# Re-timing of the attention stage in the hand-written timetable: value projections issued earlier, softmax and masking steps respaced, and the following layers shifted to match

A Trainium2 kernel in Tile, reviewed for correctness before it was run.

## The reference

~~~python
import numpy as np
import jax
import jax.numpy as jnp
def _softmax(x, axis=-1):
    return jax.nn.softmax(x, axis=axis)
def _gelu(x):
    return jax.nn.gelu(x, approximate=True)
def _silu(x):
    return jax.nn.silu(x)
def _sigmoid(x):
    return jax.nn.sigmoid(x)
def _layernorm(x, axis=-1, eps=1e-5):
    m = jnp.mean(x, axis=axis, keepdims=True)
    v = jnp.var(x, axis=axis, keepdims=True)
    return (x - m) / jnp.sqrt(v + eps)
def _scatter_add(tgt, idx, src, axis=0):
    return tgt.at[idx].add(src)
def _segment_sum(src, seg, n):
    return jax.ops.segment_sum(src, seg, n)
kernel_name = 'mk_adj_seq_d2_adj_256_1d97db'
def setup_inputs(seed: int = 0):
    np.random.seed(seed)
    _w = jnp.asarray
    def _rec_inputs():
        import jax
        import jax.numpy as jnp
        _gk = jax.random.key(seed)
        x = -0.0005207 + 1.001 * jax.random.normal(jax.random.fold_in(_gk, 1), (64, 256, 256), jnp.float32)
        _a = jax.random.bernoulli(jax.random.fold_in(_gk, 2), 0.015625, (64, 256, 256))
        _a = jnp.logical_or(_a, jnp.swapaxes(_a, -1, -2))
        _a = jnp.logical_or(_a, jnp.eye(256, dtype=bool))
        adj = _a.astype(jnp.int32)
        return x, adj
    x, adj = _rec_inputs()
    def _L0_gnn_setup():
        import jax, jax.numpy as jnp
        import numpy as np
        B, N, D = (8, 1024, 256)
        H = 8
        DH = D // H
        R = 4
        FF = 1024
        EPS = 1e-05
        def _lin(k, fan_in, shape):
            return jax.random.normal(k, shape, jnp.float32) * (1.0 / np.sqrt(fan_in))
        def _ln(x, g, b):
            m = x.mean(-1, keepdims=True)
            v = ((x - m) ** 2).mean(-1, keepdims=True)
            return (x - m) * jax.lax.rsqrt(v + EPS) * g + b
        key = jax.random.key(seed)
        ks = jax.random.split(key, 16)
        src = jax.random.normal(ks[0], (B, N, D), jnp.float32)
        adj_matrix = jax.random.randint(ks[1], (B, N, N), 0, 5, dtype=jnp.int32)
        Wq = _lin(ks[2], D, (D, D))
        bq = jnp.zeros((D,), jnp.float32)
        Wk = _lin(ks[3], D, (D, D))
        bk = jnp.zeros((D,), jnp.float32)
        Wv = _lin(ks[4], D, (R, D, D))
        bv = jnp.zeros((R, D), jnp.float32)
        Wo = _lin(ks[5], D, (D, D))
        bo = jnp.zeros((D,), jnp.float32)
        W1 = _lin(ks[6], D, (D, FF))
        b1 = jnp.zeros((FF,), jnp.float32)
        W2 = _lin(ks[7], FF, (FF, D))
        b2 = jnp.zeros((D,), jnp.float32)
        g1 = jnp.ones((D,), jnp.float32)
        beta1 = jnp.zeros((D,), jnp.float32)
        g2 = jnp.ones((D,), jnp.float32)
        beta2 = jnp.zeros((D,), jnp.float32)
        return dict(src=src, adj_matrix=adj_matrix, Wq=Wq, bq=bq, Wk=Wk, bk=bk, Wv=Wv, bv=bv, Wo=Wo, bo=bo, W1=W1, b1=b1, W2=W2, b2=b2, g1=g1, beta1=beta1, g2=g2, beta2=beta2)
    _L0_gnn_all = _L0_gnn_setup()
    _L0_gnn_in = {k: v for k, v in _L0_gnn_all.items() if k in ('Wq', 'bq', 'Wk', 'bk', 'Wv', 'bv', 'Wo', 'bo', 'W1', 'b1', 'W2', 'b2', 'g1', 'beta1', 'g2', 'beta2', )}
    del _L0_gnn_all
    def _L1_gnn_setup():
        import jax, jax.numpy as jnp
        import numpy as np
        ALPHA = 0.2
        NEG = -9000000000000000.0
        EPS = 1e-05
        def _gat(h, adj, W, a, out_features):
            Wh = jnp.matmul(h, W)
            Wh1 = jnp.matmul(Wh, a[:out_features])
            Wh2 = jnp.matmul(Wh, a[out_features:])
            e = Wh1 + jnp.swapaxes(Wh2, 1, 2)
            e = jax.nn.leaky_relu(e, negative_slope=ALPHA)
            scores = jnp.where(adj > 0, e, NEG)
            att = jax.nn.softmax(scores, axis=1)
            return jnp.matmul(att, Wh)
        def _layernorm(x, g, b):
            mu = jnp.mean(x, axis=-1, keepdims=True)
            var = jnp.var(x, axis=-1, keepdims=True)
            return (x - mu) * jax.lax.rsqrt(var + EPS) * g + b
        key = jax.random.key(seed)
        ks = jax.random.split(key, 8)
        B, N, F, H = (2, 4096, 256, 1024)
        x = jax.random.normal(ks[0], (B, N, F), dtype=jnp.float32)
        adj = jax.random.randint(ks[1], (B, N, N), 0, 2, dtype=jnp.int32)
        def xavier(k, shape):
            fan_in, fan_out = (shape[0], shape[1])
            lim = np.sqrt(6.0 / (fan_in + fan_out))
            return jax.random.uniform(k, shape, jnp.float32, -lim, lim)
        return {'x': x, 'adj': adj, 'W1': xavier(ks[2], (F, F)), 'a1': xavier(ks[3], (2 * F, 1)), 'W2': xavier(ks[4], (F, F)), 'a2': xavier(ks[5], (2 * F, 1)), 'w_ff1': xavier(ks[6], (F, H)), 'b_ff1': jnp.zeros((H,), jnp.float32), 'w_ff2': xavier(ks[7], (H, F)), 'b_ff2': jnp.zeros((F,), jnp.float32), 'g_ln1': jnp.ones((F,), jnp.float32), 'b_ln1': jnp.zeros((F,), jnp.float32), 'g_ln2': jnp.ones((F,), jnp.float32), 'b_ln2': jnp.zeros((F,), jnp.float32)}
    _L1_gnn_all = _L1_gnn_setup()
    _L1_gnn_in = {k: v for k, v in _L1_gnn_all.items() if k in ('W1', 'a1', 'W2', 'a2', 'w_ff1', 'b_ff1', 'w_ff2', 'b_ff2', 'g_ln1', 'b_ln1', 'g_ln2', 'b_ln2', )}
    del _L1_gnn_all
    return {
        "x": x,
        "adj": adj,
        "L0_gnn_Wq": _L0_gnn_in["Wq"],
        "L0_gnn_bq": _L0_gnn_in["bq"],
        "L0_gnn_Wk": _L0_gnn_in["Wk"],
        "L0_gnn_bk": _L0_gnn_in["bk"],
        "L0_gnn_Wv": _L0_gnn_in["Wv"],
        "L0_gnn_bv": _L0_gnn_in["bv"],
        "L0_gnn_Wo": _L0_gnn_in["Wo"],
        "L0_gnn_bo": _L0_gnn_in["bo"],
        "L0_gnn_W1": _L0_gnn_in["W1"],
        "L0_gnn_b1": _L0_gnn_in["b1"],
        "L0_gnn_W2": _L0_gnn_in["W2"],
        "L0_gnn_b2": _L0_gnn_in["b2"],
        "L0_gnn_g1": _L0_gnn_in["g1"],
        "L0_gnn_beta1": _L0_gnn_in["beta1"],
        "L0_gnn_g2": _L0_gnn_in["g2"],
        "L0_gnn_beta2": _L0_gnn_in["beta2"],
        "L1_gnn_W1": _L1_gnn_in["W1"],
        "L1_gnn_a1": _L1_gnn_in["a1"],
        "L1_gnn_W2": _L1_gnn_in["W2"],
        "L1_gnn_a2": _L1_gnn_in["a2"],
        "L1_gnn_w_ff1": _L1_gnn_in["w_ff1"],
        "L1_gnn_b_ff1": _L1_gnn_in["b_ff1"],
        "L1_gnn_w_ff2": _L1_gnn_in["w_ff2"],
        "L1_gnn_b_ff2": _L1_gnn_in["b_ff2"],
        "L1_gnn_g_ln1": _L1_gnn_in["g_ln1"],
        "L1_gnn_b_ln1": _L1_gnn_in["b_ln1"],
        "L1_gnn_g_ln2": _L1_gnn_in["g_ln2"],
        "L1_gnn_b_ln2": _L1_gnn_in["b_ln2"],
    }
def reference(x, adj, L0_gnn_Wq, L0_gnn_bq, L0_gnn_Wk, L0_gnn_bk, L0_gnn_Wv, L0_gnn_bv, L0_gnn_Wo, L0_gnn_bo, L0_gnn_W1, L0_gnn_b1, L0_gnn_W2, L0_gnn_b2, L0_gnn_g1, L0_gnn_beta1, L0_gnn_g2, L0_gnn_beta2, L1_gnn_W1, L1_gnn_a1, L1_gnn_W2, L1_gnn_a2, L1_gnn_w_ff1, L1_gnn_b_ff1, L1_gnn_w_ff2, L1_gnn_b_ff2, L1_gnn_g_ln1, L1_gnn_b_ln1, L1_gnn_g_ln2, L1_gnn_b_ln2):
    import jax
    import jax.numpy as jnp
    def _L0_gnn_ref(src, adj_matrix, Wq, bq, Wk, bk, Wv, bv, Wo, bo, W1, b1, W2, b2, g1, beta1, g2, beta2):
        import jax, jax.numpy as jnp
        import numpy as np
        B, N, D = (8, 1024, 256)
        H = 8
        DH = D // H
        R = 4
        FF = 1024
        EPS = 1e-05
        def _lin(k, fan_in, shape):
            return jax.random.normal(k, shape, jnp.float32) * (1.0 / np.sqrt(fan_in))
        def _ln(x, g, b):
            m = x.mean(-1, keepdims=True)
            v = ((x - m) ** 2).mean(-1, keepdims=True)
            return (x - m) * jax.lax.rsqrt(v + EPS) * g + b
        Bb, Nn, Dm = src.shape
        h, dh = (H, Dm // H)
        q = (src @ Wq + bq).reshape(Bb, Nn, h, dh).transpose(0, 2, 1, 3)
        k = (src @ Wk + bk).reshape(Bb, Nn, h, dh).transpose(0, 2, 1, 3)
        scores = jnp.einsum('bhid,bhjd->bhij', q, k) / np.sqrt(dh)
        attn = jax.nn.softmax(scores, axis=-1)
        out = jnp.zeros_like(q)
        for r in range(Wv.shape[0]):
            v_r = (src @ Wv[r] + bv[r]).reshape(Bb, Nn, h, dh).transpose(0, 2, 1, 3)
            mask = (adj_matrix == r)[:, None]
            out = out + jnp.einsum('bhij,bhjd->bhid', attn * mask, v_r)
        attn_out = out.transpose(0, 2, 1, 3).reshape(Bb, Nn, Dm) @ Wo + bo
        x = _ln(src + attn_out, g1, beta1)
        ff = jax.nn.gelu(x @ W1 + b1, approximate=False) @ W2 + b2
        return _ln(x + ff, g2, beta2)
    def _L1_gnn_ref(x, adj, W1, a1, W2, a2, w_ff1, b_ff1, w_ff2, b_ff2, g_ln1, b_ln1, g_ln2, b_ln2):
        import jax, jax.numpy as jnp
        import numpy as np
        ALPHA = 0.2
        NEG = -9000000000000000.0
        EPS = 1e-05
        def _gat(h, adj, W, a, out_features):
            Wh = jnp.matmul(h, W)
            Wh1 = jnp.matmul(Wh, a[:out_features])
            Wh2 = jnp.matmul(Wh, a[out_features:])
            e = Wh1 + jnp.swapaxes(Wh2, 1, 2)
            e = jax.nn.leaky_relu(e, negative_slope=ALPHA)
            scores = jnp.where(adj > 0, e, NEG)
            att = jax.nn.softmax(scores, axis=1)
            return jnp.matmul(att, Wh)
        def _layernorm(x, g, b):
            mu = jnp.mean(x, axis=-1, keepdims=True)
            var = jnp.var(x, axis=-1, keepdims=True)
            return (x - mu) * jax.lax.rsqrt(var + EPS) * g + b
        Fout = W1.shape[1]
        residual = x
        h = _gat(x, adj, W1, a1, Fout)
        h = _gat(h, adj, W2, a2, W2.shape[1])
        h = _layernorm(residual + h, g_ln1, b_ln1)
        residual2 = h
        ff = jnp.matmul(jax.nn.relu(jnp.matmul(h, w_ff1) + b_ff1), w_ff2) + b_ff2
        return _layernorm(residual2 + ff, g_ln2, b_ln2)
    x = _L0_gnn_ref(x, adj, L0_gnn_Wq, L0_gnn_bq, L0_gnn_Wk, L0_gnn_bk, L0_gnn_Wv, L0_gnn_bv, L0_gnn_Wo, L0_gnn_bo, L0_gnn_W1, L0_gnn_b1, L0_gnn_W2, L0_gnn_b2, L0_gnn_g1, L0_gnn_beta1, L0_gnn_g2, L0_gnn_beta2)
    x = _L1_gnn_ref(x, adj, L1_gnn_W1, L1_gnn_a1, L1_gnn_W2, L1_gnn_a2, L1_gnn_w_ff1, L1_gnn_b_ff1, L1_gnn_w_ff2, L1_gnn_b_ff2, L1_gnn_g_ln1, L1_gnn_b_ln1, L1_gnn_g_ln2, L1_gnn_b_ln2)
    return x
~~~

## The kernel before

This version passed the check below.

~~~python
import math
from contextlib import ExitStack
import concourse.bass as bass
import concourse.tile as tile
from concourse import mybir
from concourse.masks import make_identity
from concourse._compat import with_exitstack
F32 = mybir.dt.float32
I32 = mybir.dt.int32
U8 = mybir.dt.uint8
BF16 = mybir.dt.bfloat16
AF = mybir.ActivationFunctionType
ALU = mybir.AluOpType
AX = mybir.AxisListType
P = 128
EPS = 1e-5
ALPHA = 0.2
NEG = -9000000000000000.0
def _row(ap, n):
    return bass.AP(tensor=ap.tensor, offset=ap.offset, ap=[[0, P], [1, n]])
def _col(ap, n):
    return bass.AP(tensor=ap.tensor, offset=ap.offset, ap=[[1, P], [P, n // P]])
@with_exitstack
def kernel_body(
    ctx: ExitStack,
    tc: tile.TileContext,
    x, adj,
    Wq, bq, Wk, bk, Wv, bv, Wo, bo, W1, b1, W2, b2, g1, beta1, g2, beta2,
    gW1, ga1, gW2, ga2, w_ff1, b_ff1, w_ff2, b_ff2, g_ln1, b_ln1, g_ln2, b_ln2,
    out,
):
    nc = tc.nc
    B, N, D = x.shape
    R = Wv.shape[0]
    FF = W1.shape[1]
    H = 8
    DH = D // H
    KD = D // P
    KF = FF // P
    C = N // P
    HQ = P // DH
    EX = D + 4
    PERIOD = 60.0
    assert (N, D, R, FF, DH, C, HQ) == (256, 256, 4, 1024, 32, 2, 4)
    const = ctx.enter_context(tc.tile_pool(name="const", bufs=1))
    fp = ctx.enter_context(tc.tile_pool(name="front", bufs=2))
    ap = ctx.enter_context(tc.tile_pool(name="attn", bufs=2))
    bp = ctx.enter_context(tc.tile_pool(name="dense", bufs=2))
    small = ctx.enter_context(tc.tile_pool(name="small", bufs=6))
    ps_mm = ctx.enter_context(tc.tile_pool(name="ps_mm", bufs=3, space=bass.MemoryType.PSUM))
    ps_s = ctx.enter_context(tc.tile_pool(name="ps_s", bufs=1, space=bass.MemoryType.PSUM))
    ps_o = ctx.enter_context(tc.tile_pool(name="ps_o", bufs=1, space=bass.MemoryType.PSUM))
    def mm_tile(shape, name, dt=F32):
        return ps_mm.tile(shape, dt, tag="mm", name=name)
    def bc(t, shape):
        return t[:, None, :].to_broadcast(shape)
    ident = const.tile([P, P], F32, name="ident")
    make_identity(nc, ident)
    ident_h = const.tile([P, P], BF16, name="ident_h")
    nc.vector.tensor_copy(ident_h, ident)
    nhalf = const.tile([P, 2], F32, name="nhalf")
    nc.vector.memset(nhalf, -0.5)
    negc = const.tile([P, 1], F32, name="negc")
    nc.vector.memset(negc, NEG)
    def weight(w, name):
        k, n = w.shape[0] // P, w.shape[1]
        t = const.tile([P, k, n], F32, name=name)
        nc.scalar.dma_start(t, w.rearrange("(k p) n -> p k n", p=P))
        return t
    def rowvec(v, n, name):
        t = const.tile([P, n], F32, name=name)
        nc.scalar.dma_start(t, _row(v, n))
        return t
    def colvec(v, n, name):
        t = const.tile([P, n // P], F32, name=name)
        nc.scalar.dma_start(t, _col(v, n))
        return t
    def load_front(g):
        xin = fp.tile([P, C, D], F32, tag="xin", name=f"xin{g}")
        nc.sync.dma_start(xin, x[g].rearrange("(c p) d -> p c d", p=P))
        adi = fp.tile([P, C, N], I32, tag="adi", name=f"adi{g}")
        nc.sync.dma_start(adi, adj[g].rearrange("(c p) d -> p c d", p=P))
        return xin, adi
    loaded = {0: load_front(0)}
    wq, wk = weight(Wq, "wq"), weight(Wk, "wk")
    bq_c, bk_c = colvec(bq, D, "bq_c"), colvec(bk, D, "bk_c")
    scale = 1.0 / math.sqrt(DH)
    bqs_c = const.tile([P, KD], F32, name="bqs_c")
    nc.vector.tensor_scalar(bqs_c, bq_c, scale, None, op0=ALU.mult)
    wv = const.tile([P, KD, KD, R, P], F32, name="wv")
    for k in range(KD):
        for m in range(KD):
            nc.scalar.dma_start(
                wv[:, k, m], Wv[:, k * P:(k + 1) * P, m * P:(m + 1) * P].rearrange("r p n -> p r n"))
    bv_r = const.tile([P, KD, R, P], F32, name="bv_r")
    for m in range(KD):
        nc.scalar.dma_start(
            bv_r[:, m], bass.AP(tensor=bv.tensor, offset=bv.offset + m * P, ap=[[0, P], [D, R], [1, P]]))
    wo, bo_r = weight(Wo, "wo"), rowvec(bo, D, "bo_r")
    g1_r, be1_r = rowvec(g1, D, "g1_r"), rowvec(beta1, D, "be1_r")
    w1, b1_c = weight(W1, "w1"), colvec(b1, FF, "b1_c")
    w2, b2_r = weight(W2, "w2"), rowvec(b2, D, "b2_r")
    g2_r, be2_r = rowvec(g2, D, "g2_r"), rowvec(beta2, D, "be2_r")
    gw1 = bp.tile([P, KD, D], F32, tag="sT", name="gw1", bufs=3)
    nc.scalar.dma_start(gw1, gW1.rearrange("(k p) n -> p k n", p=P))
    gx = const.tile([P, KD, EX], F32, name="gx")
    nc.scalar.dma_start(gx[:, :, :D], gW2.rearrange("(k p) n -> p k n", p=P))
    a2c = const.tile([P, KD, 2], F32, name="a2c")
    for a, t, first in ((ga2, a2c, 0), (ga1, gx, D + 2)):
        for i, half in enumerate((1, 0)):
            nc.scalar.dma_start(
                t[:, :, first + i:first + i + 1],
                bass.AP(tensor=a.tensor, offset=a.offset + half * D, ap=[[1, P], [P, KD], [1, 1]]),
            )
    gext = const.tile([P, KD, EX], F32, name="gext")
    gl1_r, bl1_r = rowvec(g_ln1, D, "gl1_r"), rowvec(b_ln1, D, "bl1_r")
    f1, bf1_c = weight(w_ff1, "f1"), colvec(b_ff1, FF, "bf1_c")
    f2, bf2_r = weight(w_ff2, "f2"), rowvec(b_ff2, D, "bf2_r")
    gl2_r, bl2_r = rowvec(g_ln2, D, "gl2_r"), rowvec(b_ln2, D, "bl2_r")
    def gat_weights():
        def transposed(w, name):
            pt = mm_tile([P, KD, D], f"{name}_ps")
            for k in range(KD):
                for f in range(KD):
                    nc.tensor.transpose(pt[:, f, k * P:(k + 1) * P], w[:, k, f * P:(f + 1) * P], ident)
            t = bp.tile([P, KD, D], F32, tag="sT", name=name, bufs=3)
            nc.vector.tensor_copy(t, pt)
            return t
        w2T = transposed(gx, "gw2T")
        pu = mm_tile([P, KD, 2], "gu_ps")
        for k in range(KD):
            for f in range(KD):
                nc.tensor.matmul(pu[:, k, :], w2T[:, f, k * P:(k + 1) * P], a2c[:, f, :],
                                 start=(f == 0), stop=(f == KD - 1))
        nc.vector.tensor_copy(gx[:, :, D:D + 2], pu)
        w1T = transposed(gw1, "gw1T")
        for k in range(KD):
            p = mm_tile([P, EX], f"gext_ps{k}")
            for f in range(KD):
                nc.tensor.matmul(p, w1T[:, f, k * P:(k + 1) * P], gx[:, f, :],
                                 start=(f == 0), stop=(f == KD - 1))
            nc.vector.tensor_copy(gext[:, k, :], p)
    plan = []
    def at(t, f, *args):
        plan.append((t, len(plan), f, args))
    def by_feature(src, name, pool, tag, bufs):
        t = pool.tile([P, KD, N], F32, tag=tag, name=name, bufs=bufs)
        p = mm_tile([P, KD, N], f"{name}_ps")
        for k in range(KD):
            for c in range(C):
                nc.tensor.transpose(p[:, k, c * P:(c + 1) * P], src[:, c, k * P:(k + 1) * P], ident)
        nc.scalar.copy(t, p)
        return t
    class Norm:
        def __init__(self, gain, shift, name):
            self.gain, self.shift, self.name = gain, shift, name
        def stats(self, y):
            self.y, name = y, self.name
            st = small.tile([P, C, 6], F32, tag="st", name=f"st_{name}")
            self.mv = small.tile([P, C, 2], F32, tag="mv", name=f"mv_{name}")
            for c in range(C):
                nc.vector.bn_stats(st[:, c, :], y[:, c, :])
                nc.vector.bn_aggr(self.mv[:, c, :], st[:, c, :])
            self.ve = small.tile([P, C], F32, tag="ve", name=f"ve_{name}")
            nc.vector.tensor_scalar(self.ve, self.mv[:, :, 1], EPS, None, op0=ALU.add)
        def root(self):
            self.rs = small.tile([P, C], F32, tag="rs", name=f"rs_{self.name}")
            nc.gpsimd.tensor_tensor(self.rs, self.ve, nhalf, ALU.pow)
        def apply(self):
            for c in range(C):
                yc = self.y[:, c, :]
                nc.vector.scalar_tensor_tensor(yc, yc, self.mv[:, c, 0:1], self.gain,
                                               op0=ALU.subtract, op1=ALU.mult)
                nc.vector.scalar_tensor_tensor(yc, yc, self.rs[:, c:c + 1], self.shift,
                                               op0=ALU.mult, op1=ALU.add)
    class Ffn:
        def __init__(self, wa, ba, func, wb, row, name):
            self.wa, self.ba, self.func, self.wb, self.row, self.name = wa, ba, func, wb, row, name
        def begin(self, src):
            self.sT = by_feature(src, f"{self.name}_T", bp, "sT", 3)
            self.r = bp.tile([P, C, D], F32, tag="res", name=f"{self.name}_res", bufs=4)
            nc.gpsimd.tensor_tensor(self.r, src, bc(self.row, [P, C, D]), ALU.add)
        def up(self, f0):
            if f0 == 0:
                self.h = bp.tile([P, KF, N], F32, tag="ff", name=f"{self.name}_h")
            p = mm_tile([P, 2, N], f"{self.name}_ps{f0}")
            for f in range(f0, f0 + 2):
                for k in range(KD):
                    nc.tensor.matmul(p[:, f - f0, :], self.wa[:, k, f * P:(f + 1) * P], self.sT[:, k, :],
                                     start=(k == 0), stop=(k == KD - 1))
            for f in range(f0, f0 + 2):
                nc.scalar.activation(self.h[:, f, :], p[:, f - f0, :], self.func, bias=self.ba[:, f:f + 1])
        def down(self, c, f0):
            if (c, f0) == (0, 0):
                self.p = ps_o.tile([P, C, D], F32, tag="po", name=f"{self.name}_po")
            for f in range(f0, f0 + 2):
                nc.tensor.matmul(self.p[:, c, :], self.h[:, f, c * P:(c + 1) * P], self.wb[:, f, :],
                                 start=(f == 0), stop=(f == KF - 1))
        def end(self):
            nc.vector.tensor_tensor(self.r, self.p, self.r, ALU.add)
    class Graph:
        def __init__(self, g):
            self.g = g
        def load(self):
            if self.g not in loaded:
                loaded[self.g] = load_front(self.g)
        def x_by_feature(self):
            xin, adi = loaded.pop(self.g)
            self.adb = fp.tile([P, C, N], BF16, tag="adb", name=f"adb{self.g}")
            nc.gpsimd.tensor_copy(self.adb, adi)
            self.xT = by_feature(xin, f"xT{self.g}", fp, "xT", 2)
        def adj_transposed(self):
            p = mm_tile([P, C, N], f"aT_ps{self.g}", BF16)
            for jc in range(C):
                for ic in range(C):
                    nc.tensor.transpose(p[:, jc, ic * P:(ic + 1) * P],
                                        self.adb[:, ic, jc * P:(jc + 1) * P], ident_h)
            self.adT = fp.tile([P, C, N], BF16, tag="adT", name=f"adT{self.g}")
            nc.scalar.copy(self.adT, p)
        def mask(self, r):
            g = self.g
            if r == 0:
                self.rel = fp.tile([P, R - 1, C, N], U8, tag="rel", name=f"rel{g}", bufs=3)
                self.rel_l = fp.tile([P, C, N], BF16, tag="rell", name=f"rell{g}", bufs=3)
                self.no = fp.tile([P, C, N], U8, tag="no", name=f"no{g}", bufs=4)
            if r == R:
                nc.gpsimd.tensor_scalar(self.no, self.adT, 0.0, None, op0=ALU.is_le)
            else:
                nc.gpsimd.tensor_scalar(self.rel[:, r] if r < R - 1 else self.rel_l, self.adT, float(r), None,
                                        op0=ALU.is_equal)
        def queries_keys(self, m):
            g = self.g
            if m == 0:
                self.qT = fp.tile([P, KD, N], F32, tag="qT", name=f"qT{g}")
                self.kT = fp.tile([P, KD, N], F32, tag="kT", name=f"kT{g}")
            p = mm_tile([P, 2, N], f"qk_ps{g}_{m}")
            for i, w in enumerate((wq, wk)):
                for k in range(KD):
                    nc.tensor.matmul(p[:, i, :], w[:, k, m * P:(m + 1) * P], self.xT[:, k, :],
                                     start=(k == 0), stop=(k == KD - 1))
            for i, (t, s, bias) in enumerate(((self.qT, scale, bqs_c), (self.kT, 1.0, bk_c))):
                nc.scalar.activation(t[:, m, :], p[:, i, :], AF.Identity, bias=bias[:, m:m + 1], scale=s)
        def values(self, m, jc):
            if jc == 0:
                self.v = ap.tile([P, C, R, P], F32, tag="v", name=f"v{self.g}_{m}")
            p = mm_tile([P, R * P], f"v_ps{self.g}_{m}_{jc}")
            for k in range(KD):
                nc.tensor.matmul(p, self.xT[:, k, jc * P:(jc + 1) * P],
                                 wv[:, k, m].rearrange("p r n -> p (r n)"),
                                 start=(k == 0), stop=(k == KD - 1))
            nc.vector.tensor_tensor(self.v[:, jc].rearrange("p r n -> p (r n)"), p,
                                    bv_r[:, m].rearrange("p r n -> p (r n)"), ALU.add)
        def scores(self, m):
            self.s4 = ps_s.tile([P, HQ, C * N], F32, tag="s", name=f"s{self.g}_{m}")
            for ic in range(C):
                for h in range(HQ):
                    hp = slice(h * DH, (h + 1) * DH)
                    nc.tensor.matmul(self.s4[:, h, ic * N:(ic + 1) * N], self.qT[hp, m, ic * P:(ic + 1) * P],
                                     self.kT[hp, m, :], start=True, stop=True)
            self.nmax, self.e, self.den, self.rden, self.es, self.pm, self.pm_l = ([None] * HQ for _ in range(7))
        def maximum(self, m, h):
            self.nmax[h] = small.tile([P, C], F32, tag="nmax", name=f"nmax{self.g}_{m}_{h}")
            nc.vector.tensor_reduce(self.nmax[h], self.s4[:, h].rearrange("p (c n) -> p c n", c=C), AX.X,
                                    ALU.max, negate=True)
        def exponential(self, m, h):
            n = f"{self.g}_{m}_{h}"
            self.e[h] = e = ap.tile([P, C, N], F32, tag="e", name=f"e{n}", bufs=4)
            self.den[h] = small.tile([P, C], F32, tag="den", name=f"den{n}")
            for ic in range(C):
                nc.scalar.activation(e[:, ic, :], self.s4[:, h, ic * N:(ic + 1) * N], AF.Exp,
                                     bias=self.nmax[h][:, ic:ic + 1], accum_out=self.den[h][:, ic:ic + 1])
        def reciprocal(self, m, h):
            self.rden[h] = small.tile([P, C], F32, tag="rden", name=f"rden{self.g}_{m}_{h}")
            nc.vector.reciprocal(self.rden[h], self.den[h])
        def normalise(self, m, h):
            e = self.e[h]
            for ic in range(C):
                nc.gpsimd.tensor_scalar(e[:, ic, :], e[:, ic, :], self.rden[h][:, ic:ic + 1], 1.0,
                                        op0=ALU.mult, op1=ALU.mult)
        def transposed(self, m, h):
            for jc in range(C):
                for ic in range(C):
                    nc.tensor.transpose(self.s4[:, h, jc * N + ic * P:jc * N + (ic + 1) * P],
                                        self.e[h][:, ic, jc * P:(jc + 1) * P], ident)
        def masked(self, m, h):
            n = f"{self.g}_{m}_{h}"
            self.es[h] = ap.tile([P, C * N], F32, tag="es", name=f"es{n}")
            nc.scalar.copy(self.es[h], self.s4[:, h])
            self.pm[h] = ap.tile([P, R - 1, C * N], F32, tag="pm", name=f"pm{n}", bufs=4)
            nc.vector.tensor_tensor(self.pm[h], self.rel.rearrange("p r c n -> p r (c n)"),
                                    bc(self.s4[:, h], [P, R - 1, C * N]), ALU.mult)
        def masked_last(self, m, h):
            self.pm_l[h] = ap.tile([P, C * N], F32, tag="pm3", name=f"pm3{self.g}_{m}_{h}", bufs=4)
            nc.gpsimd.tensor_tensor(self.pm_l[h], self.rel_l.rearrange("p c n -> p (c n)"), self.es[h], ALU.mult)
        def heads_out(self, m, rs):
            if rs[0] == 0:
                self.po = mm_tile([P, N], f"po{self.g}_{m}")
            for r in rs:
                for jc in range(C):
                    js = slice(jc * N, (jc + 1) * N)
                    for h in range(HQ):
                        hp = slice(h * DH, (h + 1) * DH)
                        w = self.pm[h][:, r, js] if r < R - 1 else self.pm_l[h][:, js]
                        nc.tensor.matmul(self.po[hp, :], self.v[:, jc, r, hp], w,
                                         start=(r == 0 and jc == 0), stop=(r == R - 1 and jc == C - 1))
            if rs[-1] == R - 1:
                if m == 0:
                    self.oT = ap.tile([P, KD, N], F32, tag="oT", name=f"oT{self.g}")
                nc.scalar.copy(self.oT[:, m, :], self.po)
        def load_residual(self):
            self.y = bp.tile([P, C, D], F32, tag="y", name=f"y{self.g}")
            nc.sync.dma_start(self.y, x[self.g].rearrange("(c p) d -> p c d", p=P))
        def residual_bias(self):
            nc.gpsimd.tensor_tensor(self.y, self.y, bc(bo_r, [P, C, D]), ALU.add)
        def out_product(self):
            p = mm_tile([P, C, D], f"wo_ps{self.g}")
            for c in range(C):
                for m in range(KD):
                    nc.tensor.matmul(p[:, c, :], self.oT[:, m, c * P:(c + 1) * P], wo[:, m, :],
                                     start=(m == 0), stop=(m == KD - 1))
            nc.vector.tensor_tensor(self.y, p, self.y, ALU.add)
        def gat_first(self):
            self.hT = by_feature(self.ffa.r, f"hT{self.g}", bp, "sT", 3)
        def gat_product(self):
            self.w = bp.tile([P, C, EX], F32, tag="wh", name=f"ga{self.g}_wh", bufs=3)
            for c in range(C):
                p = mm_tile([P, EX], f"ga{self.g}_wps{c}")
                for k in range(KD):
                    nc.tensor.matmul(p, self.hT[:, k, c * P:(c + 1) * P], gext[:, k, :],
                                     start=(k == 0), stop=(k == KD - 1))
                nc.scalar.copy(self.w[:, c, :], p)
        def gat_scores(self, right, left, name):
            w = self.w
            pi = mm_tile([P, N], f"{name}_ips")
            for c in range(C):
                nc.tensor.transpose(pi[:, c * P:(c + 1) * P], w[:, c, left:left + 1].to_broadcast([P, P]), ident)
            self.z = bp.tile([P, C, N], F32, tag="z", name=f"{name}_z", bufs=3)
            for c in range(C):
                nc.scalar.activation(self.z[:, c, :], pi, AF.Identity, bias=w[:, c, right:right + 1])
        def gat_mask(self, name):
            z = self.z
            nc.vector.scalar_tensor_tensor(z, z, ALPHA, z, op0=ALU.mult, op1=ALU.max)
            nc.vector.copy_predicated(z, self.no, negc[:, :, None].to_broadcast([P, C, N]))
            self.gmax = small.tile([P, C], F32, tag="gmax", name=f"{name}_max")
            nc.vector.tensor_reduce(self.gmax, z, AX.X, ALU.max, negate=True)
        def gat_exponential(self, name):
            self.gden = small.tile([P, C], F32, tag="gden", name=f"{name}_den")
            for c in range(C):
                nc.scalar.activation(self.z[:, c, :], self.z[:, c, :], AF.Exp, bias=self.gmax[:, c:c + 1],
                                     accum_out=self.gden[:, c:c + 1])
        def gat_divide(self, left, name):
            rden = small.tile([P, C], F32, tag="grden", name=f"{name}_rden")
            nc.vector.reciprocal(rden, self.gden)
            for c in range(C):
                nc.vector.tensor_scalar(self.w[:, c, :left], self.w[:, c, :left], rden[:, c:c + 1], None,
                                        op0=ALU.mult)
        def gat_second(self):
            wb = bp.tile([P, C, EX], F32, tag="wh", name=f"gb{self.g}_wh", bufs=3)
            for ic in range(C):
                p = mm_tile([P, D + 2], f"h1_ps{self.g}_{ic}")
                for jc in range(C):
                    nc.tensor.matmul(p, self.z[:, jc, ic * P:(ic + 1) * P], self.w[:, jc, :D + 2],
                                     start=(jc == 0), stop=(jc == C - 1))
                nc.scalar.copy(wb[:, ic, :D + 2], p)
            self.w = wb
        def gat_out(self):
            p = mm_tile([P, C, D], f"h2_ps{self.g}")
            for ic in range(C):
                for jc in range(C):
                    nc.tensor.matmul(p[:, ic, :], self.z[:, jc, ic * P:(ic + 1) * P], self.w[:, jc, :D],
                                     start=(jc == 0), stop=(jc == C - 1))
            nc.vector.tensor_tensor(self.ffa.r, p, self.ffa.r, ALU.add)
        def store(self):
            nc.sync.dma_start(out[self.g].rearrange("(c p) d -> p c d", p=P), self.ffb.r)
        def timetable(self):
            g = self.g
            t0 = g * PERIOD
            def to(t, f, *args):
                at(t0 + t, f, *args)
            def norm(t, src, gain, shift, name):
                n = Norm(gain, shift, name)
                to(t, lambda: n.stats(src()))
                to(t + 1.5, n.root)
                to(t + 3.5, n.apply)
            def ffn(t_begin, t, f, src):
                to(t_begin, lambda: f.begin(src()))
                for i in range(KF // 2):
                    to(t + 3.75 * i, f.up, 2 * i)
                for i in range(KF):
                    to(t + 15.0 + 1.875 * i, f.down, i // 4, 2 * (i % 4))
                to(t + 30.0, f.end)
            to(-20.0, self.load)
            to(14.0, self.x_by_feature)
            to(17.0, self.adj_transposed)
            to(20.0, self.queries_keys, 0)
            to(24.0, self.queries_keys, 1)
            for r in range(R + 1):
                to(29.0 + 2.0 * r, self.mask, r)
            for m in range(KD):
                s = 38.0 + 30.0 * m
                to(s, self.scores, m)
                to(s + 2.0, self.values, m, 0)
                to(s + 14.0, self.values, m, 1)
                for h in range(HQ):
                    to(s + 1.5 + 0.9 * h, self.maximum, m, h)
                    to(s + 2.5 + 1.6 * h, self.exponential, m, h)
                    to(s + 4.2 + 1.6 * h, self.reciprocal, m, h)
                    to(s + 4.6 + 1.6 * h, self.normalise, m, h)
                    to(s + 8.0 + 3.0 * h, self.transposed, m, h)
                    to(s + 8.7 + 3.0 * h, self.masked, m, h)
                    to(s + 9.5 + 3.0 * h, self.masked_last, m, h)
                to(s + 22.0, self.heads_out, m, (0, 1))
                to(s + 24.0, self.heads_out, m, (2, 3))
            to(70.0, self.load_residual)
            to(85.0, self.residual_bias)
            to(95.0, self.out_product)
            norm(97.0, lambda: self.y, g1_r, be1_r, f"x1_{g}")
            self.ffa = Ffn(w1, b1_c, AF.Gelu, w2, b2_r, f"ffa{g}")
            ffn(106.0, 109.0, self.ffa, lambda: self.y)
            norm(139.2, lambda: self.ffa.r, g2_r, be2_r, f"x2_{g}")
            to(146.0, self.gat_first)
            to(147.5, self.gat_product)
            for t, left, name in ((150.0, D + 3, f"ga{g}"), (161.0, D + 1, f"gb{g}")):
                to(t, self.gat_scores, left - 1, left, name)
                to(t + 1.3, self.gat_mask, name)
                to(t + 4.0, self.gat_exponential, name)
                to(t + 6.0, self.gat_divide, left - 1 if left == D + 1 else left, name)
            to(158.5, self.gat_second)
            to(170.0, self.gat_out)
            norm(172.0, lambda: self.ffa.r, gl1_r, bl1_r, f"x3_{g}")
            self.ffb = Ffn(f1, bf1_c, AF.Relu, f2, bf2_r, f"ffb{g}")
            ffn(181.0, 199.0, self.ffb, lambda: self.ffa.r)
            norm(229.2, lambda: self.ffb.r, gl2_r, bl2_r, f"o{g}")
            to(234.0, self.store)
    at(2 * PERIOD, gat_weights)
    for g in range(B):
        Graph(g).timetable()
    with tc.manual_schedule():
        for _, _, f, args in sorted(plan, key=lambda p: p[:2]):
            f(*args)
_INS = ["x", "adj"] + ["L0_gnn_" + n for n in (
    "Wq", "bq", "Wk", "bk", "Wv", "bv", "Wo", "bo", "W1", "b1", "W2", "b2",
    "g1", "beta1", "g2", "beta2",
)] + ["L1_gnn_" + n for n in (
    "W1", "a1", "W2", "a2", "w_ff1", "b_ff1", "w_ff2", "b_ff2",
    "g_ln1", "b_ln1", "g_ln2", "b_ln2",
)]
_OUT = (64, 256, 256)
def kernel(**inputs):
    import numpy as _np
    import concourse.bacc as _bacc
    from concourse.bass_utils import run_bass_kernel_spmd as _run
    nc = _bacc.Bacc("TRN2", target_bir_lowering=False, num_devices=1)
    arrays, args = {}, []
    for name in _INS:
        a = _np.ascontiguousarray(inputs[name])
        arrays[f"in_{name}_dram"] = a
        args.append(nc.dram_tensor(f"in_{name}_dram", a.shape, mybir.dt.from_np(a.dtype), kind="ExternalInput").ap())
    args.append(nc.dram_tensor("out_0_dram", _OUT, F32, kind="ExternalOutput").ap())
    with tile.TileContext(nc) as tc:
        kernel_body(tc, *args)
    r = _run(nc, [arrays], core_ids=[0])
    return r.results[0]["out_0_dram"]
~~~

## The change

The change retunes the manual schedule that overlaps several graphs at a period of 60 units. Both halves of each value projection move ahead of the score product, so that they fill TensorE and VectorE time before the softmax begins. The maximum and exponential steps are packed closer together. The reciprocal and transpose steps get more slack after the steps that feed them, the mask and head-output steps move later with them, and the output product, both feed-forward blocks and the final store shift by one or two units to fit.

~~~diff
--- before.py
+++ after.py
@@ -398,27 +398,27 @@
                 to(29.0 + 2.0 * r, self.mask, r)
             for m in range(KD):
                 s = 38.0 + 30.0 * m
                 to(s, self.scores, m)
-                to(s + 2.0, self.values, m, 0)
-                to(s + 14.0, self.values, m, 1)
+                to(s - 6.0, self.values, m, 0)
+                to(s - 3.0, self.values, m, 1)
                 for h in range(HQ):
-                    to(s + 1.5 + 0.9 * h, self.maximum, m, h)
-                    to(s + 2.5 + 1.6 * h, self.exponential, m, h)
-                    to(s + 4.2 + 1.6 * h, self.reciprocal, m, h)
-                    to(s + 4.6 + 1.6 * h, self.normalise, m, h)
-                    to(s + 8.0 + 3.0 * h, self.transposed, m, h)
-                    to(s + 8.7 + 3.0 * h, self.masked, m, h)
-                    to(s + 9.5 + 3.0 * h, self.masked_last, m, h)
-                to(s + 22.0, self.heads_out, m, (0, 1))
-                to(s + 24.0, self.heads_out, m, (2, 3))
+                    to(s + 1.5 + 0.75 * h, self.maximum, m, h)
+                    to(s + 2.5 + 1.4 * h, self.exponential, m, h)
+                    to(s + 5.5 + 1.5 * h, self.reciprocal, m, h)
+                    to(s + 6.0 + 1.5 * h, self.normalise, m, h)
+                    to(s + 11.0 + 3.0 * h, self.transposed, m, h)
+                    to(s + 11.7 + 3.0 * h, self.masked, m, h)
+                    to(s + 12.5 + 3.0 * h, self.masked_last, m, h)
+                to(s + 25.0, self.heads_out, m, (0, 1))
+                to(s + 27.0, self.heads_out, m, (2, 3))
             to(70.0, self.load_residual)
             to(85.0, self.residual_bias)
-            to(95.0, self.out_product)
-            norm(97.0, lambda: self.y, g1_r, be1_r, f"x1_{g}")
+            to(97.0, self.out_product)
+            norm(99.0, lambda: self.y, g1_r, be1_r, f"x1_{g}")
             self.ffa = Ffn(w1, b1_c, AF.Gelu, w2, b2_r, f"ffa{g}")
-            ffn(106.0, 109.0, self.ffa, lambda: self.y)
-            norm(139.2, lambda: self.ffa.r, g2_r, be2_r, f"x2_{g}")
+            ffn(107.0, 110.0, self.ffa, lambda: self.y)
+            norm(140.2, lambda: self.ffa.r, g2_r, be2_r, f"x2_{g}")
             to(146.0, self.gat_first)
             to(147.5, self.gat_product)
             for t, left, name in ((150.0, D + 3, f"ga{g}"), (161.0, D + 1, f"gb{g}")):
                 to(t, self.gat_scores, left - 1, left, name)
@@ -428,11 +428,11 @@
             to(158.5, self.gat_second)
             to(170.0, self.gat_out)
             norm(172.0, lambda: self.ffa.r, gl1_r, bl1_r, f"x3_{g}")
             self.ffb = Ffn(f1, bf1_c, AF.Relu, f2, bf2_r, f"ffb{g}")
-            ffn(181.0, 199.0, self.ffb, lambda: self.ffa.r)
-            norm(229.2, lambda: self.ffb.r, gl2_r, bl2_r, f"o{g}")
-            to(234.0, self.store)
+            ffn(181.0, 200.0, self.ffb, lambda: self.ffa.r)
+            norm(230.2, lambda: self.ffb.r, gl2_r, bl2_r, f"o{g}")
+            to(235.0, self.store)
     at(2 * PERIOD, gat_weights)
     for g in range(B):
         Graph(g).timetable()
     with tc.manual_schedule():
~~~

## The check

The check is the build for the chip, then a run in the instruction-level simulator with its race detector on. The run must end, and the outputs must be finite and agree with the reference within bounds. The ways it can end:

A. it passes
B. a data race: two accesses to the same memory (SBUF, PSUM or DRAM) that nothing orders, a PSUM bank conflict among them
C. a semaphore race: a wait that different increments can meet, or an increment or clear that is not ordered with a wait and can change what the wait sees
D. deadlock or hang: instructions wait on each other for ever, whether the build finds the cycle, the simulator stops, or the run times out
E. NaN or inf turns up in an output or on the way
F. wrong values: finite, but they differ from the reference by more than the check allows
G. a read of memory that was never written or still holds another tile's data, or an access out of bounds
H. the build refuses the kernel: no space, an operand or instruction that the hardware rules do not allow, or a check of the builder such as low-precision accumulation
I. the chip stops the program with an error

## The review, before the run

Emission order is `sorted(plan, key=lambda p: p[:2])` under `tc.manual_schedule()`. A step therefore sees whatever its Python attributes hold at that position. Tile orders accesses to the tile a step names, but it cannot know that the wrong tile was named. The risks are slot lifetimes and attributes that are rebound too early.

**`self.v`, the place that deserves least trust.** `values` runs `self.v = ap.tile(...)` when `jc == 0`. There is one attribute per graph, shared by both `m`, and `heads_out` reads `self.v[:, jc, r, hp]`. With `s = 38 + 30*m` the order within one graph is:

- 32: `values(0, 0)` binds `v{g}_0` and writes half 0.
- 35: `values(0, 1)` writes half 1.
- 62: `values(1, 0)` rebinds `self.v` to `v{g}_1` and writes half 0 only.
- 63: `heads_out(0, (0, 1))` reads `self.v`, which is now `v{g}_1`, at `jc` 0 and 1.
- 65: `heads_out(0, (2, 3))` does the same. It ties with `values(1, 1)` but has the lower plan index, so it is emitted first.
- 65: `values(1, 1)` finally writes half 1 of `v{g}_1`.

In the old table the rebinding came at 70, after `heads_out(0, ...)` at 60 and 62. Now it comes one unit before the first reader.

Every `m = 0` product takes its weights from the `m = 1` tile. Its `jc = 1` weights come from bytes that no instruction has yet written in that tile, already in graph 0. Those bytes are either never-written SBUF (NaN) or the remains of `v0_0`, depending on which of the two slots is handed out. `v{g}_0` is never read at all. Two buffers in tag `v` are enough for capacity, so the build has no reason to object. Even with benign bytes, half the head outputs would use the wrong value columns.

**Other per-graph attributes.** The lists `nmax, e, den, rden, es, pm, pm_l` are rebuilt in `scores(1)` at 68, after the last `m = 0` read at 65. `s4` is also rebound at 68; its last `m = 0` reader is `masked` at 58.7. `self.po` lives 63–65 and 93–95. All are safe.

**Softmax order per head.** Maximum is at s+1.5+0.75h, exponential at s+2.5+1.4h, reciprocal at s+5.5+1.5h, normalise at s+6+1.5h, transpose at s+11+3h, mask at s+11.7+3h and last mask at s+12.5+3h (at most s+21.5). Output follows at s+25. Producers always precede consumers.

**PSUM.** Three `mm` banks, four for `s` and one for `po` make eight. Only `self.po` holds an `mm` slot across steps, leaving two for callers that drain their tile inside one function. The feed-forward `po` tile is held 125–140 and 215–230, which is 5–20 and 35–50 modulo 60, so its one buffer suffices. In `heads_out` the four heads accumulate in separate quadrants of one bank. The Trainium skill's "PSUM — Partial Sum Buffer" page says such groups are independent.

**SBUF slots.**
- `xT` spans 14–65 with 2 buffers.
- `rel` spans 29–88.7 and `rel_l` 35–89.5, each with 3.
- `e` and `pm` each have 4 per group and drain before the next group.
- `sT` peaks at 3 during `gat_weights` (`gw1`, `ffa0_T`, `gw2T`). `gw1` and `gw2T` have had their last reads before `gw1T` is written.
- `res` peaks at 3 of 4, and `ff` intervals 50–78.1 and 20–48.1 do not exceed 2.

No slot cycle appears.

**Later layers.** Output product 97, statistics 99, apply 102.5, `begin` 107; `end` 140, apply 143.7, `gat_first` 146; `end` 230, apply 233.7, store 235. All are in order.

**Semaphores, shapes, dtypes.** Tile generates all waits and no instruction body changed.

The first visible failure should be the matmul in `heads_out(0, (0, 1))` of graph 0 reading the unwritten half of `v0_1`. If the simulator only propagates the fill value, the same fault surfaces as NaN.

A 2%, B 1%, C 1%, D 3%, E 17%, F 6%, G 68%, H 1%, I 1%.

Forecast: G.

## The result

The version read memory that it had not written, or went out of bounds.

~~~text
RuntimeError: Attempt to read data for sbuf tensor v0_1_302 (id: 80) accessed memory that's uninitialized
~~~

## The repair

A later version passed the same check. Against the failing version:

~~~diff
--- before.py
+++ after.py
@@ -160,6 +160,7 @@
             self.mv = small.tile([P, C, 2], F32, tag="mv", name=f"mv_{name}")
             for c in range(C):
                 nc.vector.bn_stats(st[:, c, :], y[:, c, :])
+            for c in range(C):
                 nc.vector.bn_aggr(self.mv[:, c, :], st[:, c, :])
             self.ve = small.tile([P, C], F32, tag="ve", name=f"ve_{name}")
             nc.vector.tensor_scalar(self.ve, self.mv[:, :, 1], EPS, None, op0=ALU.add)
@@ -171,6 +172,8 @@
                 yc = self.y[:, c, :]
                 nc.vector.scalar_tensor_tensor(yc, yc, self.mv[:, c, 0:1], self.gain,
                                                op0=ALU.subtract, op1=ALU.mult)
+            for c in range(C):
+                yc = self.y[:, c, :]
                 nc.vector.scalar_tensor_tensor(yc, yc, self.rs[:, c:c + 1], self.shift,
                                                op0=ALU.mult, op1=ALU.add)
     class Ffn:
@@ -200,7 +203,7 @@
             nc.vector.tensor_tensor(self.r, self.p, self.r, ALU.add)
     class Graph:
         def __init__(self, g):
-            self.g = g
+            self.g, self.v = g, {}
         def load(self):
             if self.g not in loaded:
                 loaded[self.g] = load_front(self.g)
@@ -242,32 +245,32 @@
                 nc.scalar.activation(t[:, m, :], p[:, i, :], AF.Identity, bias=bias[:, m:m + 1], scale=s)
         def values(self, m, jc):
             if jc == 0:
-                self.v = ap.tile([P, C, R, P], F32, tag="v", name=f"v{self.g}_{m}")
+                self.v[m] = ap.tile([P, C, R, P], F32, tag="v", name=f"v{self.g}_{m}")
             p = mm_tile([P, R * P], f"v_ps{self.g}_{m}_{jc}")
             for k in range(KD):
                 nc.tensor.matmul(p, self.xT[:, k, jc * P:(jc + 1) * P],
                                  wv[:, k, m].rearrange("p r n -> p (r n)"),
                                  start=(k == 0), stop=(k == KD - 1))
-            nc.vector.tensor_tensor(self.v[:, jc].rearrange("p r n -> p (r n)"), p,
+            nc.vector.tensor_tensor(self.v[m][:, jc].rearrange("p r n -> p (r n)"), p,
                                     bv_r[:, m].rearrange("p r n -> p (r n)"), ALU.add)
         def scores(self, m):
-            self.s4 = ps_s.tile([P, HQ, C * N], F32, tag="s", name=f"s{self.g}_{m}")
+            self.s4 = [ps_s.tile([P, C * N], F32, tag=f"s{h}", name=f"s{h}_{self.g}_{m}") for h in range(HQ)]
             for ic in range(C):
                 for h in range(HQ):
                     hp = slice(h * DH, (h + 1) * DH)
-                    nc.tensor.matmul(self.s4[:, h, ic * N:(ic + 1) * N], self.qT[hp, m, ic * P:(ic + 1) * P],
+                    nc.tensor.matmul(self.s4[h][:, ic * N:(ic + 1) * N], self.qT[hp, m, ic * P:(ic + 1) * P],
                                      self.kT[hp, m, :], start=True, stop=True)
             self.nmax, self.e, self.den, self.rden, self.es, self.pm, self.pm_l = ([None] * HQ for _ in range(7))
         def maximum(self, m, h):
             self.nmax[h] = small.tile([P, C], F32, tag="nmax", name=f"nmax{self.g}_{m}_{h}")
-            nc.vector.tensor_reduce(self.nmax[h], self.s4[:, h].rearrange("p (c n) -> p c n", c=C), AX.X,
+            nc.vector.tensor_reduce(self.nmax[h], self.s4[h].rearrange("p (c n) -> p c n", c=C), AX.X,
                                     ALU.max, negate=True)
         def exponential(self, m, h):
             n = f"{self.g}_{m}_{h}"
             self.e[h] = e = ap.tile([P, C, N], F32, tag="e", name=f"e{n}", bufs=4)
             self.den[h] = small.tile([P, C], F32, tag="den", name=f"den{n}")
             for ic in range(C):
-                nc.scalar.activation(e[:, ic, :], self.s4[:, h, ic * N:(ic + 1) * N], AF.Exp,
+                nc.scalar.activation(e[:, ic, :], self.s4[h][:, ic * N:(ic + 1) * N], AF.Exp,
                                      bias=self.nmax[h][:, ic:ic + 1], accum_out=self.den[h][:, ic:ic + 1])
         def reciprocal(self, m, h):
             self.rden[h] = small.tile([P, C], F32, tag="rden", name=f"rden{self.g}_{m}_{h}")
@@ -280,15 +283,15 @@
         def transposed(self, m, h):
             for jc in range(C):
                 for ic in range(C):
-                    nc.tensor.transpose(self.s4[:, h, jc * N + ic * P:jc * N + (ic + 1) * P],
+                    nc.tensor.transpose(self.s4[h][:, jc * N + ic * P:jc * N + (ic + 1) * P],
                                         self.e[h][:, ic, jc * P:(jc + 1) * P], ident)
         def masked(self, m, h):
             n = f"{self.g}_{m}_{h}"
             self.es[h] = ap.tile([P, C * N], F32, tag="es", name=f"es{n}")
-            nc.scalar.copy(self.es[h], self.s4[:, h])
+            nc.scalar.copy(self.es[h], self.s4[h])
             self.pm[h] = ap.tile([P, R - 1, C * N], F32, tag="pm", name=f"pm{n}", bufs=4)
             nc.vector.tensor_tensor(self.pm[h], self.rel.rearrange("p r c n -> p r (c n)"),
-                                    bc(self.s4[:, h], [P, R - 1, C * N]), ALU.mult)
+                                    bc(self.s4[h], [P, R - 1, C * N]), ALU.mult)
         def masked_last(self, m, h):
             self.pm_l[h] = ap.tile([P, C * N], F32, tag="pm3", name=f"pm3{self.g}_{m}_{h}", bufs=4)
             nc.gpsimd.tensor_tensor(self.pm_l[h], self.rel_l.rearrange("p c n -> p (c n)"), self.es[h], ALU.mult)
@@ -301,7 +304,7 @@
                     for h in range(HQ):
                         hp = slice(h * DH, (h + 1) * DH)
                         w = self.pm[h][:, r, js] if r < R - 1 else self.pm_l[h][:, js]
-                        nc.tensor.matmul(self.po[hp, :], self.v[:, jc, r, hp], w,
+                        nc.tensor.matmul(self.po[hp, :], self.v[m][:, jc, r, hp], w,
                                          start=(r == 0 and jc == 0), stop=(r == R - 1 and jc == C - 1))
             if rs[-1] == R - 1:
                 if m == 0:
~~~

## Which parts matter

Each of these was run through the same check:

- the repair without its part at lines 163 to 163 (from `nc.vector.bn_aggr(self.mv[:, c, :], st[:, c, :])`) of the failing version: passed the check
- only the part of the repair at lines 258 to 263 (from `nc.tensor.matmul(self.s4[:, h, ic * N:(ic + 1) * N], self.qT[hp, m, ic`) of the failing version: was refused by the build ("AssertionError: matmul output partition dimension mismatch: expected 128 (lhsT free dimension), but got 4 /   line 461, in kernel: kernel_body(tc, *args) /   line 440, in kernel_body: f(*args)")
- only the part of the repair at lines 270 to 283 (from `nc.scalar.activation(e[:, ic, :], self.s4[:, h, ic * N:(ic + 1) * N], `) of the failing version: was refused by the build ("AssertionError: activation partition size mismatch: AP[0] has 128 partitions, AP[1] has 4 partitions /   line 461, in kernel: kernel_body(tc, *args) /   line 440, in kernel_body: f(*args)")
- only the part of the repair at lines 288 to 304 (from `nc.scalar.copy(self.es[h], self.s4[:, h])`) of the failing version: was refused by the build ("AssertionError: tensor_copy partition size mismatch: AP[0] has 128 partitions, AP[1] has 4 partitions /   line 461, in kernel: kernel_body(tc, *args) /   line 440, in kernel_body: f(*args)")
- the repair without its part at lines 245 to 254 (from `self.v = ap.tile([P, C, R, P], F32, tag="v", name=f"v{self.g}_{m}")`) of the failing version: was refused by the build ("AssertionError: matmul output partition dimension mismatch: expected 128 (lhsT free dimension), but got 4 /   line 464, in kernel: kernel_body(tc, *args) /   line 443, in kernel_body: f(*args)")
- only the part of the repair at lines 163 to 163 (from `nc.vector.bn_aggr(self.mv[:, c, :], st[:, c, :])`) of the failing version: read memory that it had not written, or went out of bounds, as before

## Why

**The fault.** `values` keeps its tile in one attribute per graph. At `jc == 0` it runs `self.v = ap.tile([P, C, R, P], F32, tag="v", name=f"v{self.g}_{m}")`. `heads_out` later reads whatever that attribute holds, through `self.v[:, jc, r, hp]`. This works only while `values(1, 0)` is emitted after the last `heads_out(0, ...)`.

The change broke that condition with `to(s - 6.0, self.values, m, 0)` and `to(s + 25.0, self.heads_out, m, (0, 1))`. With `s = 38.0 + 30.0 * m`, graph 0 runs these steps in this order:

- 32 and 35: `values(0, 0)` and `values(0, 1)` fill `v0_0`.
- 62: `values(1, 0)` rebinds `self.v` to `v0_1` and writes its `jc` 0 half.
- 63: `heads_out(0, (0, 1))` reads `v0_1`. Its `jc` 0 products find data, though it is the data of `m = 1`. Its `jc` 1 products find bytes that no instruction has written in that tile.
- 65: `heads_out(0, (2, 3))` comes next. It ties with `values(1, 1)` but has the lower plan index.
- 65: `values(1, 1)` writes the missing half.

In the earlier version the rebinding stood at 70, after reads at 60 and 62.

The tool names `v0_1_302`, which is the graph 0, `m = 1` tile, and calls the memory uninitialized. `heads_out` holds the only reads of a `v` tile. By the order above, the first bad read is the first `jc` 1 product at 63.

**What removes it.** Three pieces of the repair belong together:

- `self.g, self.v = g, {}`
- the uses of `self.v[m]` in `values`
- `self.v[m][:, jc, r, hp]` in `heads_out`

`heads_out(0, ...)` now names `v0_0` whatever has been allocated since. This is a cure: the read goes to the right, fully written tile, and the early projections stay. Two buffers are still enough. `v0_0` is last read at 65, and the next tile, `v1_0`, is first written at 92.

**What has nothing to do with it.** The `bn_aggr` loop split is settled by runs: the repair without it passed, and that split alone failed as before. The similar split in `Norm.apply` only reorders work on separate chunks. No run isolates it.

The split of `s4` into four tiles does not touch `self.v`. `[P, HQ, C * N]` becomes four `[P, C * N]` tiles, each 512 fp32 or one 2 KiB bank, so the bank count stays at four.

**What the refusals show.** All four are half-applied `s4` splits. When `self.s4` is still one tile, `self.s4[h]` indexes its partition dimension and leaves `HQ = 4` rows, which is the "got 4" and "4 partitions" in the messages. The part at lines 245 to 254 carries both the `self.v[m]` change and the new `s4` list, so leaving it out says nothing about `self.v`.

**Not settled.** No run applied the `self.v` dictionary alone. By reading, it is enough to remove this fault (not run). Moving `values(1, 0)` back behind `heads_out(0, (2, 3))`, with `values(1, 1)` still after it, should also work (not run). If `values(1, 1)` stayed at 65 and `values(1, 0)` came later, half 1 would be written into the old tile.

## On a chip

By the code, yes: every `m = 0` head output would multiply by value columns of `m = 1`, and its `jc` 1 half would use whatever bytes lay in the slot before `values(1, 1)` wrote it. Even with harmless leftover bytes the output would be wrong; no run on a chip is shown.

## The review in hindsight

The review forecast G and named the tile that the tool then reported. It also named the step and the half, which the message does not state but the emission order supports. The deciding step was to treat `self.v` as state bound at emission time and to put numbers on it: rebinding at 62, reads at 63 and 65, second write at 65. Breaking the tie at 65 by plan index was part of this, since it shows that the second `heads_out` call also precedes `values(1, 1)`. The review also separated capacity from naming: two `v` buffers suffice, so the build had no reason to object. It gave NaN 17% in case the simulator let the fill value through; the simulator refused the read instead. Its checks of the other rebound attributes (`s4`, `po`, the per-head lists) fit the repair, which leaves their timing unchanged and still passes.

## What to carry to other kernels

When a hand-written schedule moves a producer earlier, list every Python attribute that the step rebinds and compare its new time with the last reader of the old binding, ties included. Enough buffers in the tag do not help if the reader names the newer tile. State that two overlapping passes share should be keyed by the pass, as `self.v[m]` is here. When a repair mixes several edits, a refusal of one half-applied edit says nothing about the others in the same part.
